# A change to a kernel

A Trainium2 kernel in raw Bass. Each change is traced through the code before it is run; then its result is given, and at the end why.

## The inputs

From the reference program:

~~~python
kernel_name = 'mk_conv_attn_hybrid_d4_conv_nchw1024_r4_160d8e'
~~~

The reference program's inputs, by name, type and shape:

~~~text
x: float32 [16, 256, 14, 14]
L0_conv_w1: float32 [64, 256, 1, 1]
L0_conv_b1: float32 [64]
L0_conv_g1: float32 [64]
L0_conv_be1: float32 [64]
L0_conv_w2: float32 [64, 64, 3, 3]
L0_conv_b2: float32 [64]
L0_conv_g2: float32 [64]
L0_conv_be2: float32 [64]
L0_conv_w3: float32 [256, 64, 1, 1]
L0_conv_b3: float32 [256]
L0_conv_g3: float32 [256]
L0_conv_be3: float32 [256]
L0_conv_residual_scale: float32 [1]
L1_conv_Wf: float32 [64, 256]
L1_conv_bf: float32 [64]
L1_conv_gf: float32 [64]
L1_conv_btf: float32 [64]
L1_conv_mf: float32 [64]
L1_conv_vf: float32 [64]
L1_conv_Wg: float32 [64, 256]
L1_conv_bg: float32 [64]
L1_conv_gg: float32 [64]
L1_conv_btg: float32 [64]
L1_conv_mg: float32 [64]
L1_conv_vg: float32 [64]
L1_conv_Wh: float32 [64, 256]
L1_conv_bh: float32 [64]
L1_conv_Wv: float32 [256, 64]
L1_conv_bv: float32 [256]
L2_attn_w_attn: float32 [256, 768]
L2_attn_b_attn: float32 [768]
L2_attn_w_proj: float32 [256, 256]
L2_attn_b_proj: float32 [256]
L2_ffn_norm_w: float32 [256]
L2_ffn_wq: float32 [256, 512]
L2_ffn_keys: float32 [8, 64, 2, 32]
L2_ffn_expert_down: float32 [4096, 256]
L2_ffn_expert_up: float32 [4096, 256]
L3_attn_Wq: float32 [256, 128]
L3_attn_Wk: float32 [256, 128]
L3_attn_Wv: float32 [256, 128]
L3_attn_Wout: float32 [128, 256]
L3_attn_bout: float32 [256]
L3_ffn_router_w: float32 [256, 8]
L3_ffn_w1: float32 [8, 256, 1024]
L3_ffn_b1: float32 [8, 1024]
L3_ffn_w2: float32 [8, 1024, 256]
L3_ffn_b2: float32 [8, 256]
~~~

## The kernel

This version passes the check below. Parts that the changes do not touch are left out, as marked.

~~~python
import concourse.bass as bass
from concourse import mybir
from contextlib import ExitStack
F32 = mybir.dt.float32
BF16 = mybir.dt.bfloat16
U32 = mybir.dt.uint32
ALU = mybir.AluOpType
ACT = mybir.ActivationFunctionType
LN_EXP = "natural_log_exp_and_others"
AX_X = mybir.AxisListType.X
LN_EPS, RMS_EPS = 1e-5, 1e-5
P = 128
# ... lines 13 to 16 left out
TH = HW // 2
def wait(eng, semaphore, value):
    if isinstance(value, int) and value <= 0:
        return
    eng.wait_ge(semaphore, value)
# ... lines 22 to 26 left out
class Chain:
    def __init__(self, eng, semaphore):
        self.eng, self.sem = eng, semaphore
        self.base, self.k, self.start, self.per = 0, 0, 0, None
    def turn(self, n, units=1):
        if isinstance(n, int) and n == 0:
            self.start, self.k = self.k, 0
            self.base = self.start
        else:
# ... lines 36 to 38 left out
            self.base, self.k = self.start + n * (self.per // units), 0
# ... lines 40 to 42 left out
    def wait(self, but=0):
        self.eng.wait_ge(self.sem, self.base + self.k - but)
# ... lines 45 to 55 left out
    def sb(self, name, shape, dt=F32):
        return self.ctx.enter_context(self.nc.sbuf_tensor(f"{self.name}_{name}", shape, dt))
    def ps(self, name, shape=(P, 512), dt=F32):
        return self.ctx.enter_context(self.nc.psum_tensor(f"{self.name}_{name}_ps", list(shape), dt))
    def sem(self, name):
        s = self.nc.alloc_semaphore(f"{self.name}_{name}")
        self.sems.append(s)
        return s
# ... lines 64 to 67 left out
def constants(nc, S):
# ... lines 69 to 71 left out
    with nc.Block() as block:
        @block.gpsimd
        def _(pool):
# ... lines 75 to 77 left out
            nc.gpsimd.affine_select(out=ident[:, :], in_=ident[:, :], compare_op=ALU.not_equal, fill=1.0,
                                    base=0, pattern=[[-1, P]], channel_multiplier=1).then_inc(done, 1)
            pool.wait_ge(done, 2)
    return ident, mean_w
def layer_norm(nc, name, x, xn, mean_w, eps, norm_w=None, rms_eps=None, copy_dram=None):
    N = 392
    var_scale = 1.0 if norm_w is None else 1.0 + rms_eps
    with Scope(nc, name) as S:
# ... lines 86 to 134 left out
        def _(act):
            act.preload_act_table_set(LN_EXP)
            def body(i):
# ... lines 138 to 142 left out
                for p in range(2):
# ... lines 144 to 146 left out
                    nc.scalar.activation(lnv[p][:, :], var_ps[p][:, 0:N], ACT.Ln, scale=var_scale,
                                         bias=eps_col[:, 0:1]).then_inc(ln_ready, 1)
                    act.wait_ge(ln_ready, n + 1)
                    wait(act, normed, n - 1)
                    nc.scalar.activation(rs[p][:, :], lnv[p][:, :], ACT.Exp, scale=-0.5).then_inc(rs_ready, 1)
            steps(act, n_turns, body)
        @block.vector
        def _(dve):
# ... lines 155 to 169 left out
            def scale(n, p):
# ... lines 171 to 182 left out
            def body(i):
# ... lines 184 to 187 left out
                for p in range(2):
                    n = 2 * i + p
                    centre(n + 2, p)
                    scale(n, p)
# ... lines 192 to 194 left out
            for p in range(2):
                scale(NT // N - 2 + p, p)
def l0_conv(nc, x_dram, w, x, ident):
    MID = 64
# ... lines 199 to 210 left out
    with Scope(nc, "l0") as S:
# ... lines 212 to 236 left out
        scale, shift, off = S.sb("scale", [P, 4]), S.sb("shift", [P, 4]), S.sb("off", [P, 4])
# ... lines 238 to 250 left out
        LOW, HIGH = slice(0, MID), slice(MID, P)
# ... lines 252 to 273 left out
        def _(pool):
# ... lines 275 to 278 left out
            for d in (0, MID, -MID):
                pool.wait_ge(half_in, {0: 1, MID: 2, -MID: 3}[d])
                nc.gpsimd.affine_select(out=half_sum[:, :], in_=half_sum[:, :], compare_op=ALU.not_equal, fill=0.5,
                                        base=d, pattern=[[-1, P]], channel_multiplier=1).then_inc(half_in, 1)
# ... lines 283 to 345 left out
        def _(act):
# ... lines 347 to 349 left out
            def rstd_of(n, s, var_at):
                act.wait_ge(var_ready, var_at)
                nc.scalar.activation(lnv[:, s], mv[:, s, 1], ACT.Ln, bias=eps_col[:, 0:1]).then_inc(ln_ready, 1)
                act.wait_ge(ln_ready, n + 1)
                nc.scalar.activation(rstd[:, s], lnv[:, s], ACT.Exp, scale=-0.5).then_inc(rstd_ready, 1)
                act.wait_ge(aff_ready, n + 1)
            rstd_of(0, slice(0, 1), 1)
            for j, c in enumerate(ORDER):
                dst = padded_rows(c)[LOW, :, 1:1 + HI, 1:1 + WI]
                nc.scalar.activation(dst, cps[c][LOW, 0:N].rearrange("p (b h w) -> p b h w", b=IPC, h=HI),
                                     ACT.Relu, scale=scale[LOW, 0:1], bias=shift[LOW, 0:1]).then_inc(padded_low, 1)
            act.wait_ge(col_in, 16 * N_COL + 16)
            nc.scalar.activation(rsc[:, 1:2], rsc[:, 0:1], ACT.Abs).then_inc(soft_in, 1)
            act.wait_ge(soft_in, 1)
            nc.scalar.activation(rsc[:, 2:3], rsc[:, 1:2], ACT.Exp, scale=-1.0).then_inc(soft_in, 1)
            act.wait_ge(soft_in, 2)
            nc.scalar.activation(rsc[:, 3:4], rsc[:, 2:3], ACT.Ln, bias=1.0).then_inc(soft_in, 1)
            rstd_of(1, slice(1, 2), 3)
            for c in range(NPAIR):
                nc.scalar.activation(y2[:, c, :].rearrange("p (r w) -> p r w", w=WI),
                                     cps[c][:, 0:IPC * NW].rearrange("p (r w) -> p r w", w=RW)[:, :, 0:WI],
                                     ACT.Relu, scale=scale[:, 1:2], bias=shift[:, 1:2]).then_inc(act2_done, 1)
# ... lines 372 to 374 left out
            rstd_of(2, slice(2, 4), 4)
            for i, (c, k, h) in enumerate(TILES):
                act.wait_ge(sum_done, i + 1)
                nc.scalar.activation(x_tile(i), y3[:, i, :], ACT.Relu, bias=shift3[:, k:k + 1]).then_inc(res_done, 1)
            act.wait_ge(res_done, len(TILES))
        @block.vector
        def _(dve):
# ... lines 382 to 394 left out
            def affine(n, s, g, b):
                dve.wait_ge(rstd_ready, n + 1)
                link(nc.vector.tensor_tensor(scale[:, s], g[:, :], rstd[:, s], ALU.mult))
                link(nc.vector.tensor_tensor(shift[:, s], off[:, s], scale[:, s], ALU.mult))
# ... lines 399 to 414 left out
            centre(slice(0, 1), bias1, mv[:, 0:1, 0])
            affine(0, slice(0, 1), gam1, bet1).then_inc(aff_ready, 1)
            dve.wait_ge(aff_ready, 1)
            dve.wait_ge(cleared, 3)
            for j, c in enumerate(ORDER):
                p = j % 2
                link(nc.vector.tensor_scalar(lin[p][HIGH, :], cps[c][HIGH, 0:N], scale[HIGH, 0:1], shift[HIGH, 0:1], ALU.mult, ALU.add))
# ... lines 422 to 434 left out
            centre(slice(1, 2), bias2, mv[:, 1:2, 0])
            affine(1, slice(1, 2), gam2, bet2).then_inc(aff_ready, 1)
# ... lines 437 to 447 left out
            centre(slice(2, 4), bias3, mv[:, 2:4, 0])
            link(affine(2, slice(2, 4), gam3, bet3))
            dve.wait_ge(soft_in, 3)
            link(nc.vector.scalar_tensor_tensor(rsc[:, 4:5], rsc[:, 0:1], 0.0, rsc[:, 3:4], ALU.max, ALU.add))
            nc.vector.tensor_scalar(scale3[:, :], scale[:, 2:4], rsc[:, 4:5], None, ALU.mult)
# ... lines 453 to 457 left out
def l1_attention(nc, x, expert_in, out_rows, w, ident):
    MID = 64
    EPS = 1e-5
    SCALE = MID ** -0.5
    with Scope(nc, "l1") as S:
# ... lines 463 to 471 left out
        scale, shift, tmp = S.sb("scale", [MID, 2]), S.sb("shift", [MID, 2]), S.sb("tmp", [MID, 2])
# ... lines 473 to 592 left out
        def _(act):
# ... lines 594 to 596 left out
            nc.scalar.activation(lnv[:, :], col[:, :, 4], ACT.Ln, bias=eps_col[:, 0:1]).then_inc(ln_ready, 1)
            act.wait_ge(ln_ready, 1)
            nc.scalar.activation(rstd[:, :], lnv[:, :], ACT.Exp, scale=-0.5).then_inc(rstd_ready, 1)
            act.wait_ge(aff_ready, 1)
            def inputs_out(n, p):
                act.wait_ge(fg_done, n + 1)
                wait(act, s_done, n - 1)
                for j in range(2):
                    ins = nc.scalar.activation(fg[p][:, j, :], a_ps[p][0:MID, j * HW:(j + 1) * HW], ACT.Relu,
                                               scale=scale[:, j:j + 1], bias=shift[:, j:j + 1])
# ... lines 607 to 615 left out
            def both(i, last):
                for p in range(2):
# ... lines 618 to 620 left out
                    for t in range(2):
                        ins = nc.scalar.activation(ex[p][:, t, :], s_ps[p][0:TH, t * HW:(t + 1) * HW], ACT.Exp, scale=SCALE,
                                                   bias=nm[p][:, t:t + 1], accum_out=total[p][:, t:t + 1])
# ... lines 624 to 632 left out
                for p in range(2):
# ... lines 634 to 636 left out
                    nc.scalar.activation(z[p][:, :], z_ps[0:MID, 0:HW], ACT.Identity, bias=bh[:, 0:1]).then_inc(z_ready, 1)
# ... lines 638 to 642 left out
        def _(dve):
# ... lines 644 to 648 left out
            nc.vector.tensor_tensor(scale[:, :], col[:, :, 1], rstd[:, :], ALU.mult).then_inc(link_s, 1)
            nc.vector.tensor_tensor(tmp[:, :], col[:, :, 0], col[:, :, 3], ALU.subtract).then_inc(link_s, 1)
            dve.wait_ge(link_s, 2)
            nc.vector.tensor_tensor(tmp[:, :], tmp[:, :], scale[:, :], ALU.mult).then_inc(link_s, 1)
# ... lines 653 to 678 left out
def attention(nc, name, x, mean_w, ident, heads, causal, q_scale, out_scale, load_w, w_out, b_qkv, b_out):
# ... lines 680 to 712 left out
    with Scope(nc, name) as S:
# ... lines 714 to 772 left out
        def _(sp):
# ... lines 774 to 780 left out
            def load_rest():
                for j in range(P // HR):
                    for r in range(2):
                        rows = slice(j * HR + r * D, j * HR + (r + 1) * D)
                        sp.dma_start(w_o[rows, :, :], w_out.rearrange("(e r j d) c -> r j d e c", r=2, j=P // HR, d=D)[r, j]).then_inc(o_in, 16)
                if b_qkv is not None:
                    for j in range(P // HR):
                        for r in range(2):
                            rows = slice(j * HR + r * D, j * HR + (r + 1) * D)
# ... lines 790 to 818 left out
        def _(pool):
# ... lines 820 to 832 left out
            def constants_in():
# ... lines 834 to 839 left out
                nc.gpsimd.affine_select(out=mask_s[:, :, :], in_=mask_s[:, :, :], compare_op=ALU.is_ge, fill=-1e30,
                                        base=0, pattern=[[0, 4], [-1, TH]], channel_multiplier=1).then_inc(consts, 1)
            def cut_corner(n, q, f):
# ... lines 843 to 846 left out
                nc.gpsimd.affine_select(out=corner, in_=corner, compare_op=ALU.is_ge, fill=0.0, base=0,
                                        pattern=[[0, len(hs)], [1, TH]], channel_multiplier=-1).then_inc(pt_ready, 1)
# ... lines 849 to 1004 left out
        def _(act):
# ... lines 1006 to 1010 left out
            def rstd_of(i):
                act.wait_ge(var_done, i + 1)
                nc.scalar.activation(lnv[:, :], ln_ps[:, 256:256 + HW], ACT.Ln, bias=eps_col[:, 0:1]).then_inc(ln_read, 1)
                act.wait_ge(ln_read, i + 1)
                wait(act, normed, i)
                nc.scalar.activation(rstd[:, :], lnv[:, :], ACT.Exp, scale=-0.5).then_inc(rstd_ready, 1)
            def projected(a, s):
                act.wait_ge((q_done, k_done)[s], a + 1)
                wait(act, cut[s], a)
                scale = (q_scale, 1.0)[s]
                if b_qkv is None:
                    nc.scalar.activation(full[s][:, :], io_ps[s][:, 0:MT * HW], ACT.Copy, scale=scale).then_inc(full_ready[s], 1)
                else:
                    for m in range(MT):
                        ins = nc.scalar.activation(full[s][:, m * HW:(m + 1) * HW], io_ps[s][:, m * HW:(m + 1) * HW], ACT.Identity,
                                                   scale=scale, bias=(bq, bk)[s][:, m:m + 1])
# ... lines 1027 to 1036 left out
            def inverse_sums(n, b):
# ... lines 1038 to 1043 left out
                nc.scalar.activation(rinv[e % 2][:, :], lns[:, :], ACT.Exp, scale=-1.0).then_inc(rinv_ready, 1)
# ... lines 1045 to 1082 left out
        def _(dve):
# ... lines 1084 to 1089 left out
            def scale(i):
# ... lines 1091 to 1138 left out
            for n in range(-LEAD_N, B + 1):
# ... lines 1140 to 1146 left out
                for i in range(SL):
# ... lines 1148 to 1161 left out
                    if i_n < B:
                        if i == CENTRE_AT:
                            centre(i_n)
                        if i == SCALE_AT:
                            scale(i_n)
# ... lines 1167 to 1186 left out
def peer_ffn(nc, x, xn_dram, mean_w, w, ident):
# ... lines 1188 to 1190 left out
    TT = 128
    NTILE = 2
    CT = NTILE * TT
    NCHUNK = NT // CT
    HH, PP = NTILE * NH, NTILE * NP
    J = 32
    HT = TT // 2
    NHB = 2 * NTILE
    GT = HT // 4
    R = 4
    REST = NT - NCHUNK * CT
    assert REST == HT
# ... lines 1203 to 1205 left out
    with Scope(nc, "peer") as S:
# ... lines 1207 to 1209 left out
        oh_a = [S.sb(f"oh_a{p}", [P, HT, P], BF16) for p in range(2)]
        oh_h = [S.sb(f"oh_h{p}", [P, HT, J], BF16) for p in range(2)]
        oh_l = [S.sb(f"oh_l{p}", [P, HT, J], BF16) for p in range(2)]
# ... lines 1213 to 1218 left out
        sc = [S.sb(f"sc{p}", [TT, G16, NK]) for p in range(NTILE)]
        keys_n = sc[1][0:NK, 0:NH, :].rearrange("k h r -> k (h r)")
        v16, i16 = S.sb("v16", [TT, NTILE * G16, TOP]), S.sb("i16", [TT, NTILE * G16, TOP], U32)
        cv = sc[0]
        starts_b, ranks_b = S.sb("starts_b", [TT, TOP, TOP], BF16), S.sb("ranks_b", [TT, TOP, TOP], BF16)
        flat = [oh_a[p][0:TT, :, :].rearrange("t r k -> t (r k)") for p in range(2)]
        sel = [flat[p][:, 0:TOP * PP].rearrange("t (a k) -> t a k", a=TOP) for p in range(2)]
        def behind(p, word, words, dt):
            o = TOP * PP + 2 * word
            return flat[p][:, o:o + 2 * words].bitcast(dt)
        t1, t2, t3 = (behind(0, i * PP, PP, F32) for i in range(3))
        bits, col = behind(0, 3 * PP, PP, U32), behind(0, 4 * PP, PP, U32)
        pos_b, col_b = behind(0, 5 * PP, PP // 2, BF16), behind(0, 5 * PP + PP // 2, PP // 2, BF16)
        f16 = behind(0, 6 * PP, PP, F32).rearrange("t (h a) -> t h a", a=TOP)
        p16 = behind(0, 7 * PP, PP, U32).rearrange("t (h a) -> t h a", a=TOP)
        i16f = behind(1, 0, 2 * PP, F32).rearrange("t (g a) -> t g a", a=TOP)
        step16 = behind(1, 2 * PP, PP, BF16).rearrange("t (w a h) -> t w a h", w=2, a=TOP)
        i1, i2 = t2, t3
        codes = behind(1, 3 * PP, 2 * PP, F32).rearrange("t (s k) -> t s k", s=2)
        w_all, w_high, w_low = (behind(1, (5 + i) * PP, PP, F32) for i in range(3))
        w_rounded = behind(1, 7 * PP, PP // 2, BF16)
        a_t, b_t = S.sb("a_t", [P, CT, R], BF16), S.sb("b_t", [P, CT, R], BF16)
        wh_t, wl_t = S.sb("wh_t", [P, CT, R], BF16), S.sb("wl_t", [P, CT, R], BF16)
        x_ps = [S.ps(f"x{p}") for p in range(4)]
        sim_ps = [S.ps(f"sim{p}") for p in range(2)]
        tr_ps, out_ps = S.ps("tr"), S.ps("out")
        w_in, d_in, w_turned = S.sem("w_in"), S.sem("d_in"), S.sem("w_turned")
        w_out = S.sem("w_out")
        xc_in = [S.sem(f"xc_in{p}") for p in range(2)]
        q_done, q_ready, sim_done, sim_ready = S.sem("q_done"), S.sem("q_ready"), S.sem("sim_done"), S.sem("sim_ready")
        codes_ready, tr_done, a_ready, b_ready = S.sem("codes_ready"), S.sem("tr_done"), S.sem("a_ready"), S.sem("b_ready")
        found, rounded, w_split, low_made, w_tr_done, w_ready = (
            S.sem(name) for name in ("found", "rounded", "w_split", "low_made", "w_tr_done", "w_ready"))
        oh_ready, h_done, gelu_done, m_done, g_done = S.sem("oh_ready"), S.sem("h_done"), S.sem("gelu_done"), S.sem("m_done"), S.sem("g_done")
        m_copied = S.sem("m_copied")
        halves_done, cand_ready = S.sem("halves_done"), S.sem("cand_ready")
# ... lines 1255 to 1260 stand in the diff
        NLN = NT // N
        xn = up[:, :, :].rearrange("p j d -> p (j d)")[:, 0:KC * NT].rearrange("p (k t) -> p k t", k=KC)
        room = dt[:, :, :, :].rearrange("p k j e -> p (k j e)")
        def spot(o, n=1):
            return room[:, o * N:(o + n) * N]
        sq = [spot(2 * p, 2).rearrange("p (k t) -> p k t", k=KC) for p in range(2)]
        xs, ss, lnv, rs = ([spot(4 + 2 * i + p) for p in range(2)] for i in range(4))
        eps_col, nw = room[:, 12 * N:12 * N + 1], room[:, 12 * N + 1:12 * N + 1 + KC]
        mean_ps, var_ps = x_ps[0:2], x_ps[2:4]
        summed, mean_ready, centred, squared = S.sem("summed"), S.sem("mean_ready"), S.sem("centred"), S.sem("squared")
        sq_summed, var_ready, ln_ready, rs_ready = S.sem("sq_summed"), S.sem("var_ready"), S.sem("ln_ready"), S.sem("rs_ready")
        normed, stored, nw_loaded, eps_set = S.sem("normed"), S.sem("stored"), S.sem("nw_loaded"), S.sem("eps_set")
        def tok(t, n):
            return t[:, :, n * N:(n + 1) * N]
        NPAIR = J // 2
        WEIGHTS_AT, TURN_AT = (0, J - 1), (1, J // 2 - 1)
        JS = 8
        stage = [g[:, 0:10, :].rearrange("p j t -> p (j t)")[:, 0:JS * C], g[:, 10:20, :].rearrange("p j t -> p (j t)")[:, 0:JS * C]]
        def by_halves(dram, h):
            return dram.rearrange("(i h j) d -> h i j d", h=2, j=J)[h]
        def chunks(eng, chunk):
            for p in range(2):
                chunk(p, p, CT, CT)
            with eng.Fori(1, NCHUNK // 2 - 1) as i:
                for p in range(2):
                    chunk(2 * i + p, p, CT, CT)
            for p in range(2):
                chunk(NCHUNK - 2 + p, p, CT, CT if p == 0 else REST)
            chunk(NCHUNK, 0, REST, 0)
        def tile_rows(tokens):
            return [min(TT, tokens - t0) for t0 in range(0, tokens, TT)]
        @block.sync
        def _(sp):
            sp.dma_start(nw, w["norm_w"].rearrange("(k p) -> p k", p=P), allow_slow_non_contiguous=True).then_inc(nw_loaded, 16)
            sp.dma_start(wq[:, :, :], w["wq"].rearrange("(k p) n -> p k n", p=P)).then_inc(w_in, 16)
            sp.dma_start(keys_n.rearrange("k (h r) -> k h r", h=NH), w["keys"].rearrange("h k p d -> k h (p d)")).then_inc(w_in, 16)
            def down(s):
                for h in range(2):
                    sp.dma_start(stage[s % 2][64 * h:64 * h + 64, :].rearrange("p (j d) -> p j d", j=JS),
                                 by_halves(w["expert_down"], h)[:, s * JS:(s + 1) * JS, :]).then_inc(d_in, 16)
            def store(n):
                sp.wait_ge(normed, n + 1)
                sp.dma_start(xn_dram[:, :, n * N:(n + 1) * N].rearrange("k p t -> p k t"), tok(xn, n)).then_inc(stored, 16)
            down(0)
            sp.wait_ge(d_in, 32)
            down(1)
            for n in range(NLN):
                store(n)
            sp.wait_ge(d_in, 64)
            sp.wait_ge(stored, 16 * NLN)
            for p in range(2):
                sp.dma_start(xc[p][:, :, :], xn_dram[:, :, p * CT:(p + 1) * CT].rearrange("k p t -> p k t")).then_inc(xc_in[p], 16)
            for s in range(2, J // JS):
                sp.wait_ge(w_turned, 4 * (s - 1) + 1)
                down(s)
                sp.wait_ge(d_in, 32 * (s + 1))
            sp.wait_ge(q_done, 1)
            for h in range(2):
                sp.dma_start(up[64 * h:64 * h + 64, :, :], by_halves(w["expert_up"], h)).then_inc(w_in, 16)
            def body(i):
                for p in range(2):
                    n = 2 * i + p
                    sp.wait_ge(h_done, NPAIR * (n + 1))
                    sp.dma_start(xc[p][:, :, :], xn_dram[:, :, bass.ds((n + 2) * CT, CT)].rearrange("k p t -> p k t")).then_inc(xc_in[p], 16)
            steps(sp, NCHUNK // 2 - 1, body)
            sp.wait_ge(h_done, NPAIR * (NCHUNK - 1))
            sp.dma_start(xc[0][:, :, 0:REST], xn_dram[:, :, NCHUNK * CT:NT].rearrange("k p t -> p k t")).then_inc(xc_in[0], 16)
        @block.gpsimd
        def _(pool):
            nc.gpsimd.iota(iota_f[:, :], [[1, P]], base=0, channel_multiplier=0,
                           allow_small_or_imprecise_dtypes=True).then_inc(iota_done, 1)
            nc.gpsimd.iota(ranks_b[:, :, :], [[1, TOP], [0, TOP]], base=0, channel_multiplier=0,
                           allow_small_or_imprecise_dtypes=True).then_inc(iota_done, 1)
# ... lines 1334 to 1339 stand in the diff
                v = v16[:, :, :].rearrange("t (h w) a -> t w h a", w=2)
                o = 0
                for a0, na, nb in CAND:
                    out = cv[:, hs, o:o + na * nb]
                    v1, v2 = v[:, 0, hs, a0:a0 + na], v[:, 1, hs, 0:nb]
                    if na == 1:
                        v1 = v1.broadcast_to([TT, NH, nb])
                    elif nb == 1:
                        v2 = v2.broadcast_to([TT, NH, na])
                    else:
                        out = out.rearrange("t h (a b) -> t h a b", a=na)
                        v1 = v1.unsqueeze(3).broadcast_to([TT, NH, na, nb])
                        v2 = v2.unsqueeze(2).broadcast_to([TT, NH, na, nb])
                    nc.gpsimd.tensor_tensor(out, v1, v2, ALU.add).then_inc(cand_ready, 1)
                    o += na * nb
            def index_steps(n):
                nc.gpsimd.tensor_copy(i16f, i16[:, :, :]).then_inc(i16_copied, 1)
                pool.wait_ge(i16_copied, n + 1)
                for half in range(2):
                    entries = i16f.rearrange("t (h w) a -> t w a h", w=2)[:, half, :, :]
                    nc.gpsimd.tensor_tensor(step16[:, half, 1:TOP, :], entries[:, 1:TOP, :], entries[:, 0:TOP - 1, :],
                                            ALU.subtract).then_inc(steps_ready, 1)
                    nc.gpsimd.tensor_copy(step16[:, half, 0, :], entries[:, 0, :]).then_inc(steps_ready, 1)
            def weigh(n, jp, cols):
                pool.wait_ge(gelu_done, NPAIR * n + jp + 1)
                pair = g[:, 2 * jp:2 * jp + 2, 0:cols]
                nc.gpsimd.tensor_tensor(pair, pair, act_out[jp % 2][:, :, 0:cols], ALU.mult).then_inc(g_done, 1)
            def low_parts(n):
                pool.wait_ge(w_split, n + 1)
                nc.gpsimd.tensor_tensor(w_low, w_all, w_high, ALU.subtract).then_inc(low_made, 1)
            for t in range(NTILE):
                candidates(0, t)
            index_steps(0)
            low_parts(0)
            def chunk(n, p, now, then):
                tables = dict(zip((5, 11), range(len(tile_rows(then)))))
                pool.wait_ge(m_copied, 4 * NHB * n + 4 * (now // HT))
                for jp in range(NPAIR):
                    weigh(n, jp, now)
# ... lines 1379 to 1385 left out
        def _(pe):
# ... lines 1387 to 1394 left out
            def queries(n, p, cols):
# ... lines 1396 to 1401 left out
                wait(pe, sim_ready, NTILE * n)
                wait(pe, w_ready, n)
                wait(pe, a_ready, NTILE * (n))
# ... lines 1405 to 1408 left out
                mm.then_inc(q_done, 1)
            def scores(n, t, rows):
                pe.wait_ge(q_ready, n + 1)
                if t > 0:
                    pe.wait_ge(sim_ready, NTILE * n + t)
                for m in range(4):
                    mm = nc.tensor.matmul(sim_ps[m // 2][0:rows, (m % 2) * 4 * NK:(m % 2 + 1) * 4 * NK], qt[:, m, t * TT:t * TT + rows],
                                          keys_b[:, m, :], start=True, stop=True)
                mm.then_inc(sim_done, 1)
            def hidden(n, p, cols):
                for jp in range(NPAIR):
                    b = jp % 4
                    if jp < 4:
                        pe.wait_ge(m_copied, 4 * NHB * n + 4 * (cols // HT) - 3 + jp)
                    else:
                        pe.wait_ge(gelu_done, NPAIR * n + jp - 3)
                    for jj in range(2):
                        for k in range(KC):
                            mm = nc.tensor.matmul(x_ps[b][:, jj * CT:jj * CT + cols], dt[:, k, 2 * jp + jj, :], xc[p][:, k, 0:cols],
                                                  start=(k == 0), stop=(k == KC - 1))
                    mm.then_inc(h_done, 1)
            def turn_weights(n, tiles):
                pe.wait_ge(low_made, n + 1)
                pe.wait_ge(sim_ready, NTILE * n + len(tiles))
                for s, source in enumerate((w_high, w_low)):
                    for t, rows in enumerate(tiles):
                        mm = nc.tensor.transpose(sim_ps[0][:, (s * NTILE + t) * TT:(s * NTILE + t) * TT + rows],
                                                 source[0:rows, t * NP:(t + 1) * NP], ident[0:rows, 0:rows])
                mm.then_inc(w_tr_done, 1)
            def turn(n, tiles):
                wait(pe, b_ready, NTILE * n)
                wait(pe, sim_ready, NTILE * n + len(tiles))
                for s, bank in ((1, tr_ps), (0, sim_ps[1])):
                    pe.wait_ge(codes_ready, 2 * n + 2 - s)
                    for t, rows in enumerate(tiles):
                        nc.tensor.transpose(bank[:, t * TT:t * TT + rows], codes[0:rows, s, t * NP:(t + 1) * NP],
# ... lines 1445 to 1450 stand in the diff
                    else:
                        pe.wait_ge(m_copied, 4 * NHB * n + 4 * (hb - 1) + q + 1)
                    for i in range(GT):
                        t = q * GT + i
                        nc.tensor.matmul(x_ps[q][:, i * J:(i + 1) * J], oh_a[hb % 2][:, t, :], oh_h[hb % 2][:, t, :], start=True, stop=False)
                        mm = nc.tensor.matmul(x_ps[q][:, i * J:(i + 1) * J], oh_a[hb % 2][:, t, :], oh_l[hb % 2][:, t, :], start=False, stop=True)
                    mm.then_inc(m_done, 1)
            def experts_out(n, cols, next_rows):
                wait(pe, x_done, n)
                for m in range(KC):
                    for j in range(J):
                        if m == 0 and j % 2 == 0:
                            pe.wait_ge(g_done, NPAIR * n + j // 2 + 1)
                        mm = nc.tensor.matmul(out_ps[:, m * CT:m * CT + cols], up[:, j, m * P:(m + 1) * P], g[:, j, 0:cols],
                                              start=(j == 0), stop=(j == J - 1))
                        if m == KC - 1 and j == J - 1:
                            mm.then_inc(out_done, 1)
                        if (m, j) == WEIGHTS_AT and next_rows:
                            turn_weights(n + 1, next_rows)
                        if (m, j) == TURN_AT and next_rows:
                            turn(n + 1, next_rows)
            pe.wait_ge(w_in, 16 * 2)
            for m in range(4):
                mm = nc.tensor.transpose(tr_ps[:, m * NK:(m + 1) * NK], keys_n[:, m * P:(m + 1) * P], ident[0:NK, 0:NK])
            mm.then_inc(w_turned, 1)
            for n in range(2):
                mean(n)
            for n in range(NLN):
                variance(n)
                if n + 2 < NLN:
                    mean(n + 2)
                if n == 1:
                    queries(0, 0, CT)
                if n == 3:
                    pe.wait_ge(keys_ready, 1)
                    scores(0, 0, TT)
# ... lines 1487 to 1504 left out
            turn_weights(0, [TT] * NTILE)
            turn(0, [TT] * NTILE)
            def chunk(n, p, now, then):
                next_rows = tile_rows(then)
                for hb in range(now // HT):
                    scatter(n, hb)
                    if hb == 0 and then > 0:
                        queries(n + 1, 1 - p, then)
                    if 0 < hb <= len(next_rows):
                        scores(n + 1, hb - 1, next_rows[hb - 1])
                hidden(n, p, now)
                experts_out(n, now, next_rows)
            chunks(pe, chunk)
        @block.scalar
        def _(act):
# ... lines 1520 to 1524 left out
            def root(n):
                act.wait_ge(var_ready, n + 1)
                nc.scalar.activation(lnv[n % 2], var_ps[n % 2][:, 0:N], ACT.Ln, scale=1.0 + RMS_EPS, bias=eps_col).then_inc(ln_ready, 1)
                act.wait_ge(ln_ready, n + 1)
                wait(act, normed, n - 1)
                nc.scalar.activation(rs[n % 2], lnv[n % 2], ACT.Exp, scale=-0.5).then_inc(rs_ready, 1)
            def query_out(n, cols):
                act.wait_ge(q_done, n + 1)
                for b in range(2):
                    ins = nc.scalar.activation(qt[:, 2 * b:2 * b + 2, 0:cols],
                                               sim_ps[b][:, 0:2 * CT].rearrange("p (m t) -> p m t", m=2)[:, :, 0:cols], ACT.Copy)
                ins.then_inc(q_ready, 1)
            def score_out(n, t, rows):
                act.wait_ge(sim_done, NTILE * n + t + 1)
                for b in range(2):
                    ins = nc.scalar.activation(sc[t][0:rows, 8 * b:8 * b + 8, :], sim_ps[b][0:rows, :].rearrange("p (g k) -> p g k", g=8), ACT.Copy)
                ins.then_inc(sim_ready, 1)
            act.wait_ge(eps_set, 1)
            for i in range(NLN // 2):
                for p in range(2):
                    square(2 * i + p)
                for p in range(2):
                    root(2 * i + p)
                if i == 1:
                    query_out(0, CT)
                if i == 2:
                    score_out(0, 0, TT)
            score_out(0, 1, TT)
            act.preload_act_table(ACT.Gelu)
            act.wait_ge(normed, NLN)
            for i in range(16):
                act.wait_ge(w_turned, i + 2)
                nc.scalar.activation(dt[:, :, 2 * i:2 * i + 2, :].rearrange("p k j e -> p j k e"),
                                     x_ps[i % 4][:, :].rearrange("p (j k e) -> p j k e", j=2, k=KC), ACT.Copy).then_inc(w_out, 1)
            def scattered(n, hb):
                for q in range(4):
                    act.wait_ge(m_done, 4 * NHB * n + 4 * hb + q + 1)
                    ts = slice(hb * HT + q * GT, hb * HT + (q + 1) * GT)
                    nc.scalar.activation(g[:, :, ts], x_ps[q][:, 0:GT * J].rearrange("p (t j) -> p j t", j=J), ACT.Copy).then_inc(m_copied, 1)
            def hidden_out(n, cols):
                for jp in range(NPAIR):
                    act.wait_ge(h_done, NPAIR * n + jp + 1)
# ... lines 1567 to 1572 stand in the diff
                nc.scalar.activation(w_rounded, fv, ACT.Relu).then_inc(rounded, 1)
                nc.scalar.activation(w_all, fv, ACT.Relu)
                act.wait_ge(rounded, n + 1)
                nc.scalar.activation(w_high, w_rounded, ACT.Copy).then_inc(w_split, 1)
            def weights_out(n, cols):
                act.wait_ge(w_tr_done, n + 1)
                wait(act, oh_ready, NHB * n)
                for s, dst in enumerate((wh_t, wl_t)):
                    ins = nc.scalar.activation(dst[:, 0:cols, :], sim_ps[0][:, s * CT:s * CT + cols].unsqueeze(2).broadcast_to([P, cols, R]), ACT.Copy)
                ins.then_inc(w_ready, 1)
            def turned(n, tiles):
                for t, rows in enumerate(tiles):
                    ts = slice(t * TT, t * TT + rows)
                    for i, (dst, bank, ready) in enumerate(((b_t, tr_ps, b_ready), (a_t, sim_ps[1], a_ready))):
                        act.wait_ge(tr_done, 2 * NTILE * n + (i + 1) * len(tiles))
                        nc.scalar.activation(dst[:, ts, :], bank[:, t * TT:t * TT + rows].unsqueeze(2).broadcast_to([P, rows, R]),
                                             ACT.Copy).then_inc(ready, 1)
            split_weights(0)
            weights_out(0, CT)
# ... lines 1592 to 1605 stand in the diff
                    weights_out(n + 1, then)
                turned(n + 1, next_rows)
            chunks(act, chunk)
        @block.vector
        def _(dve):
            def add_halves(n):
                wait(dve, mean_ready, n - 1)
                xt = tok(x, n)
                nc.vector.tensor_tensor(xs[n % 2], xt[:, 0, :], xt[:, 1, :], ALU.add).then_inc(summed, 1)
            def centre(n):
                dve.wait_ge(mean_ready, n + 1)
                nc.vector.tensor_tensor(tok(xn, n), tok(x, n), mean_ps[n % 2][:, 0:N].unsqueeze(1).broadcast_to([P, KC, N]),
                                        ALU.subtract).then_inc(centred, 1)
            def add_squares(n):
                dve.wait_ge(squared, n + 1)
                wait(dve, var_ready, n - 1)
                nc.vector.tensor_tensor(ss[n % 2], sq[n % 2][:, 0, :], sq[n % 2][:, 1, :], ALU.add).then_inc(sq_summed, 1)
            def scale(n):
                dve.wait_ge(rs_ready, n + 1)
                for k in range(KC):
                    xk = tok(xn, n)[:, k, :]
                    ins = nc.vector.scalar_tensor_tensor(xk, xk, nw[:, k:k + 1], rs[n % 2], ALU.mult, ALU.mult)
                ins.then_inc(normed, 1)
            nc.vector.memset(eps_col, LN_EPS * RMS_EPS).then_inc(eps_set, 1)
            for n in range(2):
                add_halves(n)
            for n in range(2):
                centre(n)
            for i in range(NLN // 2):
                for n in (2 * i, 2 * i + 1):
                    if n + 2 < NLN:
                        add_halves(n + 2)
                    add_squares(n)
                if i == 0:
                    dve.wait_ge(nw_loaded, 16)
                for n in (2 * i, 2 * i + 1):
                    if n + 2 < NLN:
                        centre(n + 2)
                    scale(n)
                if i == 1:
                    dve.wait_ge(w_turned, 1)
                    dve.wait_ge(iota_done, TOP + 3)
                    for q in range(4):
                        rows = slice(32 * q, 32 * q + 32)
# ... lines 1650 to 1652 left out
            def top16(values, indices, sources):
                for half in range(2):
                    r = slice(8 * half, 8 * half + 8)
# ... lines 1656 to 1671 left out
            parts = [(slice(0, H), slice(0, TOP)), (slice(H, TOP), slice(H, TOP))]
# ... lines 1673 to 1686 left out
            def fold(which, n, out=None):
                m = sel[which]
                if n == H:
                    low, high = (by_entry[which][:, e, H:TOP, :] for e in (slice(0, H), slice(H, TOP)))
# ... lines 1691 to 1698 left out
            def top_halves(n, t, rows):
                dve.wait_ge(sim_ready, NTILE * n + t + 1)
                nc.vector.memset(pad[:, 1 + t:2 + t], 0.0)
                groups = slice(t * G16, (t + 1) * G16)
# ... lines 1703 to 1705 left out
            def make_codes(n, tiles):
                rows = tiles[0]
                chain.wait()
                wait(dve, m_done, 4 * NHB * n)
                for t in range(len(tiles)):
                    dve.wait_ge(cand_ready, len(CAND) * (NTILE * n + t + 1))
                    nc.vector.memset(pad[:, 5 + t:6 + t], 0.0)
                    hs = slice(t * NH, (t + 1) * NH)
# ... lines 1714 to 1719 left out
                wait(dve, tr_done, 2 * NTILE * n)
# ... lines 1721 to 1735 left out
                chain.wait(but=1)
                chain.step(nc.vector.tensor_tensor(by_rank(col), pv, by_rank(bits), ALU.bitwise_and))
                chain.wait(but=1)
                fold(0, H // 2)
                chain.wait(but=1)
                chain.step(nc.vector.tensor_copy(col_b, col))
                chain.wait(but=1)
                fold(0, H // 4)
                chain.wait(but=1)
                reached(1, col_b, ranks_b)
                chain.wait(but=1)
                fold(0, 1, i1)
                chain.wait(but=1)
                times_steps(1)
                for size in (H, H // 2, H // 4, 1):
                    chain.wait()
                    fold(1, size, i2)
                chain.wait()
                chain.step(nc.vector.tensor_scalar(t1, i2, 32.0, 64.0, ALU.is_ge, ALU.mult))
                chain.wait()
                row, column = (codes[:, c, :].rearrange("t (h k) -> t k h", k=TOP) for c in range(2))
                nc.vector.scalar_tensor_tensor(column, by_rank(t1), -0.5, by_rank(i2), ALU.mult, ALU.add).then_inc(codes_ready, 1)
                nc.vector.tensor_tensor(row, by_rank(t1), by_rank(i1), ALU.add).then_inc(codes_ready, 1)
            def one_hots(n, hb):
                q = hb % 2
                wait(dve, m_done, 16 * n + 4 * (hb - 1))
                ts = slice(hb * HT, (hb + 1) * HT)
                def spread(v, columns):
                    return v[:, ts, :].unsqueeze(2).broadcast_to([P, HT, columns // R, R])
                def number(columns):
                    return iota_f[:, 0:columns].rearrange("p (r s) -> p r s", s=R).unsqueeze(1).broadcast_to([P, HT, columns // R, R])
                def view(m, columns):
                    return m[:, :, 0:columns].rearrange("p t (r s) -> p t r s", s=R)
                if hb % 2 == 0:
                    dve.wait_ge(b_ready, NTILE * n + hb // 2 + 1)
# ... lines 1771 to 1777 stand in the diff
                nc.vector.tensor_tensor(view(oh_l[q], J), view(oh_l[q], J), spread(wl_t, J), ALU.mult).then_inc(oh_ready, 1)
            def add_out(n, cols):
                dve.wait_ge(out_done, n + 1)
                xs = x[:, :, bass.ds(n * CT, cols)]
                nc.vector.tensor_tensor(xs, xs, out_ps[:, 0:KC * CT].rearrange("p (k t) -> p k t", k=KC)[:, :, 0:cols], ALU.add).then_inc(x_done, 1)
            for t in range(NTILE):
                top_halves(0, t, TT)
            make_codes(0, tile_rows(CT))
            def chunk(n, p, now, then):
                if p == 0 and now == CT:
                    chain.turn(n, 2)
                tiles, n_hb = tile_rows(now), now // HT
                for hb in range(n_hb):
                    if hb == 1:
                        dve.wait_ge(tr_done, 2 * NTILE * n + 2 * len(tiles))
                    one_hots(n, hb)
                    if hb == min(2, n_hb - 1) and not (isinstance(n, int) and n == 0):
                        add_out(n - 1, CT)
                if then > 0:
                    for t, rows in enumerate(tile_rows(then)):
                        top_halves(n + 1, t, rows)
                    make_codes(n + 1, tile_rows(then))
            chunks(dve, chunk)
            add_out(NCHUNK, REST)
def moe_ffn(nc, x, expert_in, out_rows, y_dram, mean_w, w, ident):
    E, F = 8, 1024
    CAP = NT // E
    NTILES = -(-NT // P)
    LAST = NT - P
    DUP = NTILES * P - NT
    G = 4
    NG = -(-NTILES // G)
    CW = C + 2
    KF = F // P
    ST = CAP // 4
    PIECE = 2 * HW
    NPIECE = NT // PIECE
    with Scope(nc, "moe") as S:
# ... lines 1816 to 1827 left out
        before = [S.sb(f"before{p}", [P, PAD + NTILES, E]) for p in range(2)]
        count, picked, base = S.sb("count", [P, NTILES, E]), S.sb("picked", [P, NTILES]), S.sb("base", [P, NTILES])
# ... lines 1830 to 1906 left out
        def _(pool):
            nc.gpsimd.memset(ones[:, :], 1.0).then_inc(consts, 1)
            nc.gpsimd.iota(e_num[:, :, :], [[0, NTILES], [1, E]], base=0, channel_multiplier=0,
                           allow_small_or_imprecise_dtypes=True).then_inc(consts, 1)
            nc.gpsimd.iota(spare[:, :], [[P, NTILES]], base=NT, channel_multiplier=1,
                           allow_small_or_imprecise_dtypes=True).then_inc(consts, 1)
            nc.gpsimd.iota(vacant[:, :, :], [[CAP, E], [ST, 4]], base=NT + 1, channel_multiplier=1,
                           allow_small_or_imprecise_dtypes=True).then_inc(consts, 1)
# ... lines 1915 to 1917 left out
            nc.gpsimd.affine_select(out=tri[:, :], in_=ones[:, :], compare_op=ALU.is_ge, fill=0.0,
                                    base=0, pattern=[[1, P]], channel_multiplier=-1).then_inc(consts, 1)
# ... lines 1920 to 2018 left out
        def _(act):
# ... lines 2020 to 2023 left out
            for g in range(NG):
# ... lines 2025 to 2027 left out
                nc.scalar.activation(lnv[:, a:b], mv[:, a:b, 1], ACT.Ln, bias=eps_col[:, 0:1]).then_inc(ln_ready, 1)
                act.wait_ge(ln_ready, g + 1)
                nc.scalar.activation(rs[:, a:b], lnv[:, a:b], ACT.Exp, scale=-0.5).then_inc(rs_ready, 1)
                act.wait_ge(shift_ready, g + 1)
                for j in js:
                    ins = nc.scalar.activation(rows[:, j, 0:C], row_ps(j), ACT.Identity, scale=rs[:, j:j + 1], bias=shift[:, j:j + 1])
# ... lines 2034 to 2042 left out
            def experts(i, last):
                for p in range(2):
                    e = 2 * i + p
                    wait(act, y_done, KC * (e - 1))
                    for f in range(KF):
                        act.wait_ge(h_done, KF * e + f + 1)
                        nc.scalar.activation(h[p][:, f, :], a_ps[f % 4][:, 0:CAP], ACT.Relu, bias=b1[:, bass.ds(e * KF + f, 1)]).then_inc(h_ready, 1)
# ... lines 2050 to 2057 left out
        def _(dve):
# ... lines 2059 to 2070 left out
            def spread(g):
                js = group(g)
                for j in js:
                    dve.wait_ge(turned, min(j // 2 * 2 + 2, NTILES))
                    chain.step(nc.vector.bn_stats(stats[:, j, :], row_ps(j)))
                chain.wait()
                for j in js:
                    ins = nc.vector.bn_aggr(mv[:, j, :], stats[:, j:j + 1, :])
                ins.then_inc(var_ready, 1)
# ... lines 2080 to 2084 left out
            for g in range(NG):
                spread(g)
# ... lines 2087 to 2101 left out
            chain.step(nc.vector.tensor_tensor(onehot[:, :, :], cand[:, :, :], each(first), ALU.is_equal))
            chain.wait()
            nc.vector.memset(onehot[0:DUP, NTILES - 1:NTILES, :], 0.0).then_inc(onehot_ready, 1)
            chain.step(nc.vector.tensor_scalar(base[:, :], first[:, :], float(CAP), float(CAP * E - 1), ALU.mult, ALU.add))
            chain.wait()
            chain.step(nc.vector.tensor_tensor(base[:, :], base[:, :], spare[:, :], ALU.subtract))
            chain.wait()
            chain.step(nc.vector.memset(base[0:DUP, NTILES - 1:NTILES], 0.0))
# ... lines 2110 to 2128 left out
            chain.step(nc.vector.tensor_tensor(base[:, :], base[:, :], picked[:, :], ALU.add))
            chain.wait()
            chain.step(nc.vector.scalar_tensor_tensor(base[:, :], picked[:, :], float(CAP), base[:, :], ALU.is_le, ALU.mult))
            chain.wait()
            chain.step(nc.vector.tensor_tensor(sent_f[:, :], base[:, :], spare[:, :], ALU.add))
# ... lines 2134 to 2145 left out
            def experts(i):
                for p in range(2):
# ... lines 2148 to 2150 left out
                    nc.vector.scalar_tensor_tensor(token_f[:, :], ein[p][:, :, C], 0.0, vacant[:, bass.ds(e, 1), :].rearrange("p o s -> p (o s)"),
                                                   ALU.is_equal, ALU.mult).then_inc(token_step, 1)
# ... lines 2153 to 2206 left out
~~~

## The check

Each version is built for the chip and then run in the instruction-level simulator with its race detector on. The run must end, and the outputs must be finite and agree with the reference within bounds. A version can fail by a data race, a semaphore race, a deadlock, NaN or inf, wrong values, a read of memory that it has not written, or a refusal by the build. The simulator fills memory that was never written with NaN and refuses most reads of bytes that still belong to an earlier tile.

## Change 1, to the kernel above

~~~diff
--- before.py
+++ after.py
@@ -1255,6 +1255,9 @@
         i16_copied, steps_ready = S.sem("i16_copied"), S.sem("steps_ready")
         out_done, x_done, own, keys_ready = S.sem("out_done"), S.sem("x_done"), S.sem("own"), S.sem("keys_ready")
         iota_done = S.sem("iota_done")
+        ACOLS = 24
+        col_bias = S.sb("col_bias", [P, ACOLS + 1])
+        side_ready, abs_done = S.sem("side_ready"), S.sem("abs_done")
         pad = S.sb("pad", [1, 2 + 3 * NTILE])
         block = S.block()
         N = 392
@@ -1334,6 +1337,9 @@
             for a in range(TOP):
                 nc.gpsimd.memset(starts_b[:, a, :], float(row_start[a])).then_inc(iota_done, 1)
             nc.gpsimd.memset(keys_b[:, :, :], 0.0).then_inc(iota_done, 1)
+            nc.gpsimd.iota(col_bias[:, 0:ACOLS], [[-1, ACOLS]], base=ACOLS - P, channel_multiplier=0,
+                           allow_small_or_imprecise_dtypes=True).then_inc(iota_done, 1)
+            nc.gpsimd.memset(col_bias[:, ACOLS:ACOLS + 1], 1.0).then_inc(iota_done, 1)
             def candidates(n, t):
                 pool.wait_ge(halves_done, NTILE * n + t + 1)
                 hs = slice(t * NH, (t + 1) * NH)
@@ -1445,6 +1451,7 @@
                                             ident[0:rows, 0:rows]).then_inc(tr_done, 1)
             def scatter(n, hb):
                 pe.wait_ge(oh_ready, NHB * n + hb + 1)
+                pe.wait_ge(side_ready, NHB * n + hb + 1)
                 for q in range(4):
                     if hb == 0:
                         wait(pe, gelu_done, NPAIR * n - 3 + q)
@@ -1567,6 +1574,16 @@
                     wait(act, g_done, NPAIR * n + jp - 1)
                     nc.scalar.activation(act_out[jp % 2][:, :, 0:cols], x_ps[jp % 4][:, 0:2 * CT].rearrange("p (j t) -> p j t", j=2)[:, :, 0:cols],
                                          ACT.Gelu).then_inc(gelu_done, 1)
+            def side_columns(n, hb):
+                q = hb % 2
+                wait(act, m_done, 16 * n + 4 * (hb - 1))
+                ts = slice(hb * HT, (hb + 1) * HT)
+                for k in range(ACOLS):
+                    ins = nc.scalar.activation(oh_a[q][:, :, P - ACOLS + k], a_t[:, ts, 0], ACT.Abs, bias=col_bias[:, k:k + 1])
+                ins.then_inc(abs_done, 1)
+                act.wait_ge(abs_done, NHB * n + hb + 1)
+                side = oh_a[q][:, :, P - ACOLS:P]
+                nc.scalar.activation(side, side, ACT.Relu, scale=-1.0, bias=col_bias[:, ACOLS:ACOLS + 1]).then_inc(side_ready, 1)
             def split_weights(n):
                 act.wait_ge(found, n + 1)
                 fv = f16.rearrange("t h k -> t (h k)")
@@ -1592,14 +1609,19 @@
             turned(0, [TT] * NTILE)
             def chunk(n, p, now, then):
                 next_rows = tile_rows(then)
+                n_hb = now // HT
+                for hb in range(min(2, n_hb)):
+                    side_columns(n, hb)
                 wait(act, out_done, n)
-                for hb in range(now // HT):
+                for hb in range(n_hb):
                     scattered(n, hb)
                     if hb == 0 and then > 0:
                         wait(act, g_done, NPAIR * n)
                         query_out(n + 1, then)
                     if 0 < hb <= len(next_rows):
                         score_out(n + 1, hb - 1, next_rows[hb - 1])
+                    if hb + 2 < n_hb:
+                        side_columns(n, hb + 2)
                 hidden_out(n, now)
                 if then > 0:
                     split_weights(n + 1)
@@ -1771,7 +1793,7 @@
                 chain.step(nc.vector.tensor_tensor(view(oh_l[q], J), spread(b_t, J), number(J), ALU.is_equal))
                 if hb % 2 == 0:
                     dve.wait_ge(a_ready, NTILE * n + hb // 2 + 1)
-                nc.vector.tensor_tensor(view(oh_a[q], P), spread(a_t, P), number(P), ALU.is_equal)
+                nc.vector.tensor_tensor(view(oh_a[q], P - ACOLS), spread(a_t, P - ACOLS), number(P - ACOLS), ALU.is_equal)
                 dve.wait_ge(w_ready, n + 1)
                 chain.wait()
                 nc.vector.tensor_tensor(view(oh_h[q], J), view(oh_l[q], J), spread(wh_t, J), ALU.mult)
~~~

### Trace

1. The hunks in order.
 - Hunk 1: `ACOLS = 24`, an SBUF tensor `col_bias` [128, 25] fp32 (100 bytes per partition), semaphores `side_ready` and `abs_done`.
 - Hunk 2: Pool fills `col_bias` with an iota (columns 0:24) and a memset (column 24), each incrementing `iota_done`.
 - Hunk 3: PE's `scatter` gains a wait on `side_ready`.
 - Hunk 4: ACT's `side_columns` reads `a_t` and `col_bias` and writes `oh_a[q][:, :, 104:128]`.
 - Hunk 5: ACT's `chunk` calls `side_columns` for hb 0 and 1 at the start, then for hb+2 after each `scattered`.
 - Hunk 6: DVE's one-hot compare for `oh_a` shrinks from 128 to 104 columns.

2. Values. The iota has base 24 - 128 = -104 and step -1, so column k holds -(104 + k). The Abs gives |a - (104 + k)|, stored in bf16 in column 104 + k. Integers below 128 are exact in bf16. The Relu with scale -1 and bias 1.0 gives 1 at distance 0 and 0 at distance 1 or more. This is the same one-hot as `is_equal`. First column k=0 is 104; the last, k=23, is 127. DVE covers 0:104, and 104/R = 26 is whole, so the `view` rearrange is legal. The two writers split the columns with no gap or overlap. Values close.

3. `iota_done`. Two iotas, TOP memsets and the `keys_b` memset make TOP+3, which is the value DVE waits for. The two new increments come after these in Pool order. Could they meet the wait early? Each Q7 core finishes its share of one instruction before the next, and completion needs all eight, so the first TOP+3 increments are the old ones. The threshold still stands for the same set.

4. Who orders `col_bias` before ACT reads it? `side_columns` does not wait on `iota_done`. The fills precede `candidates(0, t)` in Pool's FIFO, which increments `cand_ready`. DVE waits `cand_ready` in `make_codes(0)`, then raises `codes_ready`; PE waits for that before its transposes raise `tr_done`; ACT waits for `tr_done` in `turned(0)`. By the per-core order of step 3, the later `cand_ready` completion puts both fills behind it. The chain closes this, though only transitively.

5. Counts. NTILE = 2 gives NHB = 4, so the literal 16 in `16 * n + 4 * (hb - 1)` equals 4*NHB. `side_columns(n, hb)` increments `abs_done` and `side_ready` once. Chunk 0 ends at 4, chunk n ends at 4(n+1), and the last chunk has one half block. PE's threshold `NHB * n + hb + 1` matches on the first, middle and last trips.

6. Deadlock? For hb=0 in chunk n, ACT waits m_done 16n-4; for hb=1, 16n. Both belong to the previous chunk's scatters. The calls for hb=2 and 3 follow `scattered(0)` and `scattered(1)`, which already wait m_done 16n+4 and 16n+8, exactly the new thresholds. PE scatters 0 and 1 depend on side columns issued before any `scattered`. No cycle appears.

7. Reuse of `oh_a[q]`. The slot hb uses was last read by half block hb-2, whose final m_done is 16n + 4(hb-1). The wait covers it. At a chunk boundary the buffers also serve as scratch (`flat`). The row code step raises the last `codes_ready` after reading t1 and i1; PE transposes `codes`, raising `tr_done`; `turned` waits for all of them. `w_high` and `w_low` are finished by `w_tr_done`, awaited in `weights_out`. For the next use, `make_codes(n+1)` waits m_done 4*NHB*(n+1), behind which every scatter and its `side_ready` stand. No scratch overlap is found.

8. Relu after Abs. The in-place Relu reads 24 Abs outputs, and `act.wait_ge(abs_done, NHB * n + hb + 1)` stands between, on the last Abs. ACT is a strict FIFO, so its last completion covers the rest. This read is ordered.

9. Abs after the write of `a_t`. Formerly only DVE read `a_t`, after `dve.wait_ge(a_ready, ...)`. Now ACT reads its own output. The writer is in `turned(0, [TT] * NTILE)`: for t=0, ACT writes b_t[0:128] then a_t[0:128]; for t=1, b_t[128:256] then a_t[128:256], each with `.then_inc(ready, 1)`. Directly after it, `chunk(0, ...)` starts with `side_columns(0, 0)`, whose first Abs reads `a_t[:, 0:64, 0]`. Is a wait between? The wait is `wait(act, m_done, 16 * n + 4 * (hb - 1))` with value -4, which the helper skips because it is not positive. The `tr_done` waits for t=1 concern PE transposes, not ACT's writes. `abs_done` comes only after the reads. ACT never waits `a_ready` here.

10. Does program order on ACT suffice? FIFO order orders starts and completions, not the next instruction's read against the previous write's landing. The Trainium skill (VectorE page) measures a same-engine read-after-write as stale without a semaphore, and reports the same for a ScalarE accumulator output used as the next op's scale; it also says one intervening op removed staleness in that DVE experiment, which is an observation on silicon and no ordering for a race detector. The kernel itself puts a self-wait at such places: `act.wait_ge(ln_ready, n + 1)` before the Exp, `act.wait_ge(rounded, n + 1)` before `w_high`, although the `w_all` activation already stands between. The new `a_t` read lacks its counterpart.

11. Is some transitive order available? For n=0, hb=1, the wait value is 0 and is skipped too. Its Abs reads tokens 64:128 of the same tile; an `abs_done` wait from hb=0 stands in between, which helps by FIFO completion. For hb=0 nothing stands between. In a middle chunk, `turned(n+1)` is followed by `side_columns(n+1, 0)` with m_done 16(n+1)-4, an event of the previous chunk that precedes the new `a_t` write. The same gap recurs each chunk. hb=2 comes after earlier `abs_done` waits and closes.

12. Remaining places. Abs and Relu are filler functions in the Gelu set too, so the Gelu preload does no harm. Operands are SBUF, biases are [128, 1] fp32, the output is bf16 in SBUF: legal on ScalarE. Space grows by about 100 bytes per partition, and the total cannot be formed from the printed lines.

13. Weighing. Counts, values, buffer reuse and progress hold. The unordered access is ACT's first Abs reading `a_t[:, 0:64, 0]` after ACT's own write with no `a_ready` wait; it is present in the instruction stream on every schedule and first met in chunk 0, hb 0. The forecast is a data race on `a_t`. The remaining doubt is whether the detector treats ACT's own earlier writes as ordered, which the kernel's self-waits speak against.

Verdict before the run: it fails with a data race (chance of passing: 14 in 100).

### Result

The version failed with a data race.

~~~text
RaceCondition: Single-core race (core 0)
READ(peer_a_t) without proper synchronization with prior op WRITE(peer_a_t) which is Activation instruction #624, but this READ is only synchronized with Activation instructions through #620.
Prior Instruction I-12890 : ACT Activation wait:S[peer_tr_done]>=4 out=[dt.bfloat16@peer_a_t_set:[[1024, 128], [1, 512]]] in=[dt.float32@peer_sim1_ps_set:[[512, 128], [1, 128], [0, 4]], 0, 1, 0] func=ActivationFunctionType.Copy  update:S[peer_a_ready]++1
Current Instruction I-12895 : ACT Activation out=[dt.bfloat16@peer_oh_a0_set+104:[[8192, 128], [128, 64]]] in=[dt.bfloat16@peer_a_t_set:[[1024, 128], [4, 64]], dt.float32@peer_col_bias_set:[[25, 128], [1, 1]], 1, 0] func=ActivationFunctionType.Abs 
~~~

## Trying a fix

Step 9 found it: write #624, I-12890 in `turned`, raises `a_ready`; read I-12895 is the first Abs into `oh_a[0]` at column 104, ordered only through #620. Each half block lacks its tile's count; waiting in `side_columns` serves every call, including step 11's middle chunks.

~~~diff
--- before.py
+++ after.py
@@ -1576,4 +1576,5 @@
                                          ACT.Gelu).then_inc(gelu_done, 1)
             def side_columns(n, hb):
+                act.wait_ge(a_ready, NTILE * n + hb // 2 + 1)
                 q = hb % 2
                 wait(act, m_done, 16 * n + 4 * (hb - 1))
~~~

Tile `hb // 2` of chunk n raises `a_ready` to `NTILE * n + hb // 2 + 1`, the count DVE already uses, and the last chunk's single tile fits too. `turned` always comes first, so no deadlock arises. What remains is a fault behind the first: `col_bias` rests on a transitive chain, and ACT and DVE write interleaved columns of one buffer, disjoint in bytes but only if the detector compares the patterns exactly. Chance of passing: 83 in 100.

The patched version passed the check.

The race on `a_t` no longer appears, and the check passes; the patched version was not run on a chip. The patch cures the fault and keeps all of change 1. No half block waited for its tile's count, but only hb 0 lacked an order, since earlier `abs_done` waits cover hb 1 to 3.

## Why change 1 failed

Queue order on ScalarE or VectorE does not order a read after a write. The rule comes from the message, and the Trainium skill's VectorE page agrees. Before the change only DVE read `a_t`, behind `dve.wait_ge(a_ready, NTILE * n + hb // 2 + 1)`.

Harm on a chip is unclear and not run. With two tiles, the `b_t` and `a_t` writes of tile 1 stand between write and read. The skill's stale cases have no op between, and the one that it reports as removing staleness is a DVE op. In the last chunk, with one tile, the read follows the write directly.

The trace in hindsight. The forecast was right, and step 9 decided it by naming the write, the read and the skipped wait. The result settles the doubt of step 13: the detector does not order ACT's read after ACT's own write by queue position. The patched version also bears out steps 3, 4, 6 and 7, under the simulator only; steps 3 and 4 rest on the per-core order of Pool. Step 11 left out that the last chunk's single tile makes write and read adjacent.

To carry over. When work moves to the engine that produces its input, look for a wait or an explicit drain that puts the write before the new read. The wait that the former consumer engine used does not carry over, and a slot-reuse wait may be skipped on the first trip and count an event from before the write on later trips.
